# A change to a kernel

A Trainium2 kernel in raw Bass. Each change is traced through the code before it is run; then its result is given, and at the end why.

## The inputs

From the reference program:

~~~python
kernel_name = 'mk_vit_tower_d1_tok_img768_r4_ecd18a'
~~~

The reference program's inputs, by name, type and shape:

~~~text
x: float32 [2, 32, 128, 128]
L0_tok_conv_w: float32 [128, 32, 8, 8]
L0_tok_conv_b: float32 [128]
L0_tok_ln1_g: float32 [2, 128]
L0_tok_ln1_b: float32 [2, 128]
L0_tok_qkv_w: float32 [2, 128, 1536]
L0_tok_out_w: float32 [2, 512, 128]
L0_tok_out_b: float32 [2, 128]
L0_tok_ln2_g: float32 [2, 128]
L0_tok_ln2_b: float32 [2, 128]
L0_tok_ff1_w: float32 [2, 128, 512]
L0_tok_ff1_b: float32 [2, 512]
L0_tok_ff2_w: float32 [2, 512, 128]
L0_tok_ff2_b: float32 [2, 128]
L0_tok_lnf_g: float32 [128]
L0_tok_lnf_b: float32 [128]
L0_tok_head_w: float32 [128, 192]
L0_tok_head_b: float32 [192]
L0_attn_W_qkv: float32 [192, 576]
L0_attn_W_out: float32 [192, 192]
L0_attn_b_out: float32 [192]
L0_ffn_w_fc: float32 [768, 192]
L0_ffn_b_fc: float32 [768]
L0_ffn_w_proj: float32 [192, 768]
L0_ffn_b_proj: float32 [192]
L0_ffn_alpha_e: float32 [3]
L0_ffn_alpha_r: float32 [3]
~~~

## The kernel

This version passes the check below. Parts that the changes do not touch are left out, as marked.

~~~python
from contextlib import ExitStack
import numpy as np
import concourse.bass as bass
from concourse import mybir
F32 = mybir.dt.float32
F32R = mybir.dt.float32r
ALU = mybir.AluOpType
ACT = mybir.ActivationFunctionType
AX_X = mybir.AxisListType.X
P = 128
IMAGES, LAYERS = 2, 2
CHANNELS, SIDE, PATCH = 32, 128, 8
TOKENS = (SIDE // PATCH) ** 2
TILES = TOKENS // P
D = 128
KCONV = CHANNELS * PATCH * PATCH // P
HEADS, DH = 8, 64
INNER = HEADS * DH
PAIRS = INNER // P
FF = 512
FC = FF // P
E = 192
EC = 96
ECH = E // EC
EA, EB = 128, 64
HG = 6
KVW = EC + HG
H3, D3 = 12, 16
HMAX = 768
HC = HMAX // P
EMBED, RATIO = (96, 144, 192), (2, 3, 4)
MIX = len(EMBED) * len(RATIO)
SEG = 48
HSEG, ESEG = HMAX // SEG, E // SEG
EPS_LN, EPS_Z = 1e-5, 1e-6
STEPS = IMAGES * LAYERS
COL = {}
# ... lines 38 to 40 left out
NCOL = sum(n for _, n in COL.values())
# ... lines 42 to 45 left out
NROW = _at
GROW = 2 * D
CONV_AT = (0, 1, 4, 8, 12, KCONV)
CONV_PIECES = len(CONV_AT) - 1
def build(nc, small, convb, norm_rows0, norm_rows1, embed0, patches1, qkv_w, rest_w, rows, mix, fc_w, proj_w,
          head_w, aqkv_w, aout_w, out):
    with ExitStack() as ctx:
        def sb(name, shape, dt=F32):
            return ctx.enter_context(nc.sbuf_tensor(name, shape, dt))
        def sem(name):
            return ctx.enter_context(nc.semaphore(name))
        def per_image(name, shape, dt=F32):
            return [sb(f"{name}{i}", shape, dt) for i in range(IMAGES)]
        def parts(name, shape):
            return sb(f"{name}_hi", shape, F32R), sb(f"{name}_lo", shape, F32R)
        small_sb = sb("small_sb", [P, P + KVW + NCOL])
        ident = small_sb[:, 0:P]
        headmask = small_sb[0:EC, P:P + KVW]
        def col(name, n=0):
            at = P + KVW + COL[name][0] + n
            return small_sb[:, at:at + 1]
# ... lines 67 to 96 left out
        def outw(l, p):
            return restw[l][:, p * D:(p + 1) * D]
        def ff1w(l):
            return restw[l][:, PAIRS * D:PAIRS * D + FF]
        def ff2w(l, c):
            at = PAIRS * D + FF + c * D
            return restw[l][:, at:at + D]
        def bias_row(name, n=0, width=D):
            at = ROW[name] + n * width
            return rows_sb[:, at:at + width]
# ... lines 107 to 113 left out
        rstd = per_image("rstd", [P, TILES])
# ... lines 115 to 117 left out
        yT = per_image("yT", [P, TOKENS])
# ... lines 119 to 138 left out
        qk3e, qk3p, qk3 = (
            [spare[:, (3 * i + n) * wide:(3 * i + n + 1) * wide].rearrange("p (t n) -> p t n", t=TILES)
             for i in range(IMAGES)] for n in range(3))
# ... lines 142 to 156 left out
        bank = [ctx.enter_context(nc.psum_tensor(f"bank{i}", [P, 512], F32)) for i in range(8)]
        HROW_BANK = bank[6]
        CONV_BANK = [(bank[1], bank[5]), (bank[3], bank[6])]
        MIX_BANK = [bank[7], bank[0]]
        TURN1_BANK = [bank[4], bank[2], bank[3], bank[2]]
        TURN2_BANK = [bank[4], bank[6], bank[7], bank[4]]
        Q_BANK = [(bank[7], bank[1]), (bank[4], bank[3]), (bank[5], bank[1]), (bank[6], bank[2])]
        K_BANK = [(bank[5], bank[4]), (bank[6], bank[1]), (bank[3], bank[0]), (bank[3], bank[5])]
        KT_BANK = [(bank[2], bank[1]), (bank[0], bank[6]), (bank[4], bank[7]), (bank[5], bank[1])]
        QT_BANK = [(bank[5], bank[7]), (bank[0], bank[5]), (bank[3], bank[0]), (bank[7], bank[0])]
        ATT_BANK = [(bank[4], bank[3]), (bank[3], bank[7]), (bank[2], bank[2]), (bank[5], bank[2])]
        FF1_BANK = [(bank[4], bank[7]), (bank[0], bank[5]), (bank[4], bank[2]), (bank[5], bank[3])]
        FF2_BANK = [(bank[3], bank[0]), (bank[6], bank[4]), (bank[0], bank[7]), (bank[5], bank[4])]
        YK_BANK = [bank[4], bank[1], bank[4], bank[4]]
        VOUT_BANK = [(bank[2], bank[7]), (bank[1], bank[7])]
        CW_BANK = [bank[2], bank[6], bank[7], bank[3]]
        TURNF_BANK = [bank[6], bank[4]]
        HEAD_BANK = [bank[2], bank[7]]
        TURN3_BANK = [bank[2], bank[0]]
        TURN3_REST_BANK = [bank[7], bank[6]]
# ... lines 177 to 183 left out
        ATT3_BANK = [bank[2], bank[7]]
        QK3_BANK = [(bank[5], bank[1]), (bank[3], bank[7])]
        PROJ3_BANK = [(bank[0], bank[3]), (bank[4], bank[5])]
        FC3_BANK = [(bank[3], bank[2], bank[6]), (bank[5], bank[0], bank[0])]
        loaded = {n: sem(f"loaded_{n}") for n in (
            "aout", "aqkv", "cb", "embed0", "embed1", "embed2", "embed3", "embed4", "fc", "head",
            "mix", "patches1a", "patches1b", "proj", "qkv0k", "qkv0q", "qkv1", "rest0", "rest1",
            "rg", "rows", "small", "v0")}
        aqkv_weight_high, attention3_columns, attention3_ready, attention3_turned, attention_done, centred1 = (
            sem(n) for n in ("aqkv_weight_high", "attention3_columns", "attention3_ready", "attention3_turned", "attention_done", "centred1",))
        centred3, centred_last, coefficients_ready, context3_done, context3_ready, value_out_done = (
            sem(n) for n in ("centred3", "centred_last", "coefficients_ready", "context3_done", "context3_ready", "value_out_done",))
        value_out_ready_act, value_out_ready_dve, context_out_done, context_scaled_ready, conv_done, denominator3_ready = (
            sem(n) for n in ("value_out_ready_act", "value_out_ready_dve", "context_out_done", "context_scaled_ready", "conv_done", "denominator3_ready",))
        deviation1_ready, deviation2_ready, deviation3_ready, deviation4_ready, deviation_last_ready, fc3_done = (
            sem(n) for n in ("deviation1_ready", "deviation2_ready", "deviation3_ready", "deviation4_ready", "deviation_last_ready", "fc3_done",))
        ff1_done, ff1_weight_low, ff2_done, ff_in_high, ff_in_low, ff_in_ready = (
            sem(n) for n in ("ff1_done", "ff1_weight_low", "ff2_done", "ff_in_high", "ff_in_low", "ff_in_ready",))
        gelu3_ready, gelu_ready, h_and_proj_bias, h_mid, h_ready, head_done = (
            sem(n) for n in ("gelu3_ready", "gelu_ready", "h_and_proj_bias", "h_mid", "h_ready", "head_done",))
        head_in_ready, high3, high4, inverse3_ready, k_done, k_exp_ready = (
            sem(n) for n in ("head_in_ready", "high3", "high4", "inverse3_ready", "k_done", "k_exp_ready",))
        k_inverse_ready, k_max_ready, k_tokens_act, k_tokens_dve, k_turned, key_weight_high = (
            sem(n) for n in ("k_inverse_ready", "k_max_ready", "k_tokens_act", "k_tokens_dve", "k_turned", "key_weight_high",))
        key_weight_low0, keys_of_y_done, keys_of_y_ready_act, keys_of_y_ready_dve, last_turned, low3 = (
            sem(n) for n in ("key_weight_low0", "keys_of_y_done", "keys_of_y_ready_act", "keys_of_y_ready_dve", "last_turned", "low3",))
        low4, mean1_ready, mean2_ready, mean3_ready, mean4_ready, mean_last_ready = (
            sem(n) for n in ("low4", "mean1_ready", "mean2_ready", "mean3_ready", "mean4_ready", "mean_last_ready",))
        moments1_done, moments2_done, moments3_done, moments4_done, moments_done, moments_last_done = (
            sem(n) for n in ("moments1_done", "moments2_done", "moments3_done", "moments4_done", "moments_done", "moments_last_done",))
        normalised2, normalised4, numerators3_done, out3_done, out_ready, phi3_exp_ready = (
            sem(n) for n in ("normalised2", "normalised4", "numerators3_done", "out3_done", "out_ready", "phi3_exp_ready",))
        phi3_plus_one_ready, phi3_ready, proj3_done, proj_masks_ready, q3_columns, q3_turned = (
            sem(n) for n in ("phi3_plus_one_ready", "phi3_ready", "proj3_done", "proj_masks_ready", "q3_columns", "q3_turned",))
        q_columns_act, q_done, q_exp_ready, q_inverse_ready, q_max_ready, q_normalised = (
            sem(n) for n in ("q_columns_act", "q_done", "q_exp_ready", "q_inverse_ready", "q_max_ready", "q_normalised",))
        q_shifted, q_sum_ready, q_turned, qk3_done, query_weight_high, rest_high3 = (
            sem(n) for n in ("q_shifted", "q_sum_ready", "q_turned", "qk3_done", "query_weight_high", "rest_high3",))
        rest_high4, turned3, turned4, v3_done, v3_ready, x_and_ff2_bias = (
            sem(n) for n in ("rest_high4", "turned3", "turned4", "v3_done", "v3_ready", "x_and_ff2_bias",))
        x_mid, x_new, x_ready, xn_turned, y_high, y_low = (
            sem(n) for n in ("x_mid", "x_new", "x_ready", "xn_turned", "y_high", "y_low",))
        y_ready, y_turned = (
            sem(n) for n in ("y_ready", "y_turned",))
        consts_set = sem("consts_set")
        stored = sem("stored")
        block = ctx.enter_context(nc.Block())
        @block.sync
        def _(sp):
            def load(dst, src, name):
                sp.dma_start(dst, src).then_inc(loaded[name], 16)
            def load_embed(first, last, name):
                load(embed_sb[:, first:last, :], embed0[:, first:last, :], name)
            def load_patches(first, last, name):
                load(patches1_sb[:, first:last, :], patches1[:, first:last, :], name)
            def store(i, t):
                sp.dma_start(out[i, :, t, :], outs[i][:, t, :]).then_inc(stored, 16)
            load_embed(0, 1, "embed0")
            load_embed(1, 4, "embed1")
            load_embed(4, 8, "embed2")
# ... lines 244 to 273 left out
        def _(pe):
            def warm_up(dst, n):
                for _ in range(n):
                    mm = nc.tensor.matmul(dst[:, 0:E], ones[:, 0:P], ones[:], start=True, stop=True)
                return mm
            def conv(i, first, last):
                for c in range(first, last):
                    for t in range(TILES):
                        left = (embed_sb[:, c, D + t * P:D + (t + 1) * P] if i == 0
                                else patches1_sb[:, c, t * P:(t + 1) * P])
                        mm = nc.tensor.matmul(CONV_BANK[i][t][:, 0:D], left, embed_sb[:, c, 0:D],
                                              start=(c == 0), stop=False)
                return mm
            def conv_bias(i, t):
                return nc.tensor.matmul(CONV_BANK[i][t][:, 0:D], ones[:, 0:P], convb_sb[:], start=False, stop=True)
            def turn(dst, src):
                for t in range(TILES):
                    mm = nc.tensor.transpose(dst[:, t * P:(t + 1) * P], src[:, t, 0:D], ident)
                return mm
            def turn3(dst, dst_rest, src):
                for t in range(TILES):
                    nc.tensor.transpose(dst[:, t * P:(t + 1) * P], src[:, t, 0:EA], ident)
                    mm = nc.tensor.transpose(dst_rest[0:EB, t * P:(t + 1) * P], src[:, t, EA:E], ident)
                return mm
            def q_high(s, t):
                l, i = divmod(s, IMAGES)
                for part in range(2):
                    mm = nc.tensor.matmul(Q_BANK[s][t][:], yT_hi[i][:, t * P:(t + 1) * P],
                                          qkw_parts[l][part][:, 0:INNER], start=(part == 0), stop=False)
                return mm
            def q_low(s, t):
                l, i = divmod(s, IMAGES)
                return nc.tensor.matmul(Q_BANK[s][t][:], yT_lo[i][:, t * P:(t + 1) * P],
                                        qkw_parts[l][0][:, 0:INNER], start=False, stop=True)
            def k_high(s, c):
                l, i = divmod(s, IMAGES)
                for part in range(2):
                    mm = nc.tensor.matmul(K_BANK[s][c // 2][:, (c % 2) * TOKENS:(c % 2 + 1) * TOKENS],
                                          qkw_parts[l][part][:, INNER + c * P:INNER + (c + 1) * P], yT_hi[i][:],
                                          start=(part == 0), stop=False)
                return mm
            def k_low(s, c):
                l, i = divmod(s, IMAGES)
                return nc.tensor.matmul(K_BANK[s][c // 2][:, (c % 2) * TOKENS:(c % 2 + 1) * TOKENS],
                                        qkw_parts[l][0][:, INNER + c * P:INNER + (c + 1) * P], yT_lo[i][:],
                                        start=False, stop=True)
            def turn_k(s, t, half):
                for c in (2 * half, 2 * half + 1):
                    mm = nc.tensor.transpose(KT_BANK[s][t][:, c * P:(c + 1) * P], kexp[:, c, t * P:(t + 1) * P], ident)
                return mm
            def turn_q(s, t):
                for c in range(PAIRS):
                    mm = nc.tensor.transpose(QT_BANK[s][t][:, c * P:(c + 1) * P], qn[:, t, c * P:(c + 1) * P], ident)
                return mm
            def keys_of_y(s, t):
                return nc.tensor.matmul(YK_BANK[s][:], y[s % IMAGES][:, t, :], ktok[:, t, :],
                                        start=(t == 0), stop=(t == TILES - 1))
            def value_out(l):
                for p in range(PAIRS):
                    for odd in range(2):
                        rows = slice(odd * DH, (odd + 1) * DH)
                        at = 2 * INNER + p * P
                        mm = nc.tensor.matmul(VOUT_BANK[l][odd][:, p * D:(p + 1) * D], qkvw[l][rows, at:at + P],
                                              outw(l, p)[rows, :], start=True, stop=True)
                return mm
            def context_out(s, half):
                for p in (2 * half, 2 * half + 1):
                    for odd in range(2):
                        n = 2 * p + odd
                        mm = nc.tensor.matmul(CW_BANK[s][odd * DH:(odd + 1) * DH, p * D:(p + 1) * D],
                                              ykey[:, n * DH:(n + 1) * DH], vout[s // IMAGES][:, n, :],
                                              start=True, stop=True)
                return mm
            def attend(s, t, half):
                for c in (2 * half, 2 * half + 1):
                    mm = nc.tensor.matmul(ATT_BANK[s][t][:, 0:D], qT[:, t, c * P:(c + 1) * P], cw[:, c, :],
                                          start=(c == 0), stop=(c == PAIRS - 1))
                return mm
            def ff1_high(s, c):
                l, i = divmod(s, IMAGES)
                for part in range(2):
                    mm = nc.tensor.matmul(FF1_BANK[s][c // 2][:, (c % 2) * TOKENS:(c % 2 + 1) * TOKENS],
                                          ff1w_parts[l][part][:, c * P:(c + 1) * P], yT_hi[i][:],
                                          start=(part == 0), stop=False)
                return mm
            def ff1_low(s, c):
                l, i = divmod(s, IMAGES)
                return nc.tensor.matmul(FF1_BANK[s][c // 2][:, (c % 2) * TOKENS:(c % 2 + 1) * TOKENS],
                                        ff1w_parts[l][0][:, c * P:(c + 1) * P], yT_lo[i][:], start=False, stop=True)
            def ff2(s, c):
                for t in range(TILES):
                    mm = nc.tensor.matmul(FF2_BANK[s][t][:, 0:D], hid[:, c, t * P:(t + 1) * P],
                                          ff2w(s // IMAGES, c), start=(c == 0), stop=(c == FC - 1))
                return mm
            def mix_fc_masks():
                for c in range(ECH):
                    nc.tensor.matmul(MIX_BANK[0][:, c * HSEG:(c + 1) * HSEG], alpha_mask_e[:, c * P:(c + 1) * P],
                                     mask_hseg, start=True, stop=True)
                return nc.tensor.matmul(MIX_BANK[0][:, 128:128 + E], alpha[:], mask_e[:, 0:E], start=True, stop=True)
            def mix_proj_masks():
                for c in range(HC):
                    at = c * (ESEG + 1)
                    mm = nc.tensor.matmul(MIX_BANK[1][:, at:at + ESEG + 1], mask_h[:, c * P:(c + 1) * P],
                                          alpha_eseg[:], start=True, stop=True)
                return mm
            def head_offset():
                return nc.tensor.matmul(HROW_BANK[:, 0:E], lnf_b_wide, headw[:], start=True, stop=True)
            def head(i, t):
                return nc.tensor.matmul(HEAD_BANK[i][:, t * E:(t + 1) * E], yT[i][:, t * P:(t + 1) * P], headw[:],
                                        start=True, stop=True)
            def rows192(dst, i, t, at, stages):
                tile = slice(t * P, (t + 1) * P)
                if "high" in stages:
                    nc.tensor.matmul(dst, yT3_hi[i][:, tile], aqkvw_parts[0][:, 0, at], start=True, stop=False)
                    mm = nc.tensor.matmul(dst, yT3_hi[i][:, tile], aqkvw_parts[1][:, 0, at], start=False, stop=False)
                if "low" in stages:
                    nc.tensor.matmul(dst, yT3_lo[i][:, tile], aqkvw_parts[0][:, 0, at], start=False, stop=False)
                    nc.tensor.matmul(dst, yT3_rest[i][:, tile], aqkvw_parts[0][:, 1, at], start=False, stop=False)
                    mm = nc.tensor.matmul(dst, yT3_rest[i][:, tile], aqkvw_parts[1][:, 1, at], start=False, stop=True)
                return mm
            def qk3_high(i, t):
                return rows192(QK3_BANK[i][t][:, 0:2 * E], i, t, slice(0, 2 * E), ("high",))
            def qk3_low(i, t):
                return rows192(QK3_BANK[i][t][:, 0:2 * E], i, t, slice(0, 2 * E), ("low",))
            def v3_rows(i, t):
                return rows192(V3_BANK[i][:, t * E:(t + 1) * E], i, t, slice(2 * E, 3 * E), ("high", "low"))
            def context3(i):
                for c in range(ECH):
                    for t in range(TILES):
                        mm = nc.tensor.matmul(CTX3_BANK[i][0:EC, c * KVW:(c + 1) * KVW],
                                              qk3[i][:, t, E + c * EC:E + (c + 1) * EC], v3[i][:, t, c, :],
                                              start=(t == 0), stop=(t == TILES - 1))
                return mm
            def turn_heads(dst, src):
                for t in range(TILES):
                    for c in range(ECH):
                        at = c * TOKENS + t * P
                        mm = nc.tensor.transpose(dst[0:EC, at:at + P], src[:, t, c * EC:(c + 1) * EC], ident)
                return mm
            def numerators3(i):
                for t in range(TILES):
                    for c in range(ECH):
                        at = (t * ECH + c) * KVW
                        mm = nc.tensor.matmul(NUM3_BANK[i][:, at:at + KVW], qT3[i][:, c, t * P:(t + 1) * P],
                                              kv3[i][:, c, :], start=True, stop=True)
                return mm
            def attend3(i, t):
                for c in range(ECH):
                    mm = nc.tensor.matmul(ATT3_BANK[i][:, t * E:(t + 1) * E], attT3[i][:, c, t * P:(t + 1) * P],
                                          aoutw[:, c, :], start=(c == 0), stop=(c == ECH - 1))
                return mm
            def fc3(i, c):
                at = slice(c * P, (c + 1) * P)
                dst = FC3_BANK[i][c // 2][:, (c % 2) * TOKENS:(c % 2 + 1) * TOKENS]
                nc.tensor.matmul(dst, fcw_parts[0][:, 0, at], yT3_hi[i][:], start=True, stop=False)
                nc.tensor.matmul(dst, fcw_parts[1][:, 0, at], yT3_hi[i][:], start=False, stop=False)
                nc.tensor.matmul(dst, fcw_parts[0][:, 0, at], yT3_lo[i][:], start=False, stop=False)
                nc.tensor.matmul(dst, fcw_parts[0][:, 1, at], yT3_rest[i][:], start=False, stop=False)
                return nc.tensor.matmul(dst, fcw_parts[1][:, 1, at], yT3_rest[i][:], start=False, stop=True)
            def proj3(i, c, t):
                return nc.tensor.matmul(PROJ3_BANK[i][t][:, 0:E], hid3[i][:, c, t * P:(t + 1) * P], projw[:, c, :],
                                        start=(c == 0), stop=(c == HC - 1))
# ... lines 436 to 732 left out
            pe.wait_ge(centred_last, 2)
            turn(TURNF_BANK[0], xn[0]).then_inc(last_turned, 1)
            ff1_low(3, 2).then_inc(ff1_done, 1)
            ff1_high(3, 3)
            pe.wait_ge(head_in_ready, 1)
            head(0, 0).then_inc(head_done, 1)
            head(0, 1).then_inc(head_done, 1)
            ff1_low(3, 3).then_inc(ff1_done, 1)
            pe.wait_ge(gelu_ready, 14)
            ff2(3, 0).then_inc(ff2_done, 1)
            ff2(3, 1).then_inc(ff2_done, 1)
            pe.wait_ge(gelu_ready, 15)
            ff2(3, 2).then_inc(ff2_done, 1)
            pe.wait_ge(gelu_ready, 16)
            ff2(3, 3).then_inc(ff2_done, 1)
            pe.wait_ge(centred3, 2)
            turn3(TURN3_BANK[0], TURN3_REST_BANK[0], xn[0]).then_inc(turned3, 1)
            pe.wait_ge(high3, 1)
            qk3_high(0, 0)
            qk3_high(0, 1)
            pe.wait_ge(low3, 1)
            qk3_low(0, 0).then_inc(qk3_done, 1)
            pe.wait_ge(centred_last, 4)
            turn(TURNF_BANK[1], xn[1]).then_inc(last_turned, 1)
            qk3_low(0, 1).then_inc(qk3_done, 1)
            pe.wait_ge(head_in_ready, 2)
            head(1, 0).then_inc(head_done, 1)
            head(1, 1).then_inc(head_done, 1)
            v3_rows(0, 0).then_inc(v3_done, 1)
            v3_rows(0, 1).then_inc(v3_done, 1)
            pe.wait_ge(phi3_ready, 2)
            turn_heads(Q3_BANK[0], qk3[0]).then_inc(q3_turned, 1)
            pe.wait_ge(v3_ready, 2)
            context3(0).then_inc(context3_done, 1)
            pe.wait_ge(centred3, 4)
            pe.wait_ge(q3_columns, 1)
            turn3(TURN3_BANK[1], TURN3_REST_BANK[1], xn[1]).then_inc(turned3, 1)
            pe.wait_ge(context3_ready, 2)
            numerators3(0).then_inc(numerators3_done, 1)
            pe.wait_ge(high3, 2)
            qk3_high(1, 0)
            pe.wait_ge(low3, 2)
            qk3_low(1, 0).then_inc(qk3_done, 1)
            qk3_high(1, 1)
            pe.wait_ge(attention3_ready, 2)
            turn_heads(AT3_BANK[0], att3[0]).then_inc(attention3_turned, 1)
            qk3_low(1, 1).then_inc(qk3_done, 1)
            pe.wait_ge(attention3_columns, 1)
            pe.wait_ge(loaded["aout"], 16)
            attend3(0, 0).then_inc(out3_done, 1)
            attend3(0, 1).then_inc(out3_done, 1)
            v3_rows(1, 0).then_inc(v3_done, 1)
            v3_rows(1, 1).then_inc(v3_done, 1)
            pe.wait_ge(phi3_ready, 4)
            turn_heads(Q3_BANK[1], qk3[1]).then_inc(q3_turned, 1)
            pe.wait_ge(v3_ready, 4)
            context3(1).then_inc(context3_done, 1)
            pe.wait_ge(normalised4, 2)
            pe.wait_ge(q3_columns, 2)
            turn3(TURN4_BANK[0], TURN4_REST_BANK[0], xn[0]).then_inc(turned4, 1)
            pe.wait_ge(context3_ready, 4)
            numerators3(1).then_inc(numerators3_done, 1)
# ... lines 795 to 853 left out
        def _(dve):
            def moments(i, t, src):
                return nc.vector.bn_stats(stats[i][:, t, 0:6], src)
            def moments3(i, t):
                return nc.vector.bn_stats(stats3[i][:, t, 0:6], h[i][:, t, :])
            def mean_and_variance(i, t, of):
                return nc.vector.bn_aggr(mv[i][:, t, :], of[i][:, t, :])
            def centre_and_gain(s, t):
                l, i = divmod(s, IMAGES)
                return nc.vector.scalar_tensor_tensor(out=xg[i][:, t, :], in0=x[i][:, t, :], scalar=mv[i][:, t, 0:1],
                                                      in1=norm_rows_sb[l][:, 0:D], op0=ALU.subtract, op1=ALU.mult)
            def scale_and_offset(s, t):
                l, i = divmod(s, IMAGES)
                return nc.vector.scalar_tensor_tensor(out=y[i][:, t, :], in0=xg[i][:, t, :], scalar=rstd[i][:, t:t + 1],
                                                      in1=norm_rows_sb[l][:, D:2 * D], op0=ALU.mult, op1=ALU.add)
            def normalise(i, t, src, width):
                return nc.vector.tensor_scalar(xn[i][:, t, 0:width], src[i][:, t, 0:width], mv[i][:, t, 0:1],
                                               rstd[i][:, t:t + 1], ALU.subtract, ALU.mult)
            def centre(i, t, src, width):
                return nc.vector.tensor_scalar(xn[i][:, t, 0:width], src[i][:, t, 0:width], mv[i][:, t, 0:1], None,
                                               ALU.subtract)
            def widen_offset():
                return nc.vector.tensor_scalar(lnf_b_wide, ones[:, 0:P], col("lnf_b"), None, ALU.mult)
            def head_row_ready():
                return nc.vector.tensor_tensor(head_row[:], HROW_BANK[:, 0:E], bias_row("head_b", 0, E), ALU.add)
            def low_part(lo, exact, hi):
                return nc.vector.tensor_tensor(lo, exact, hi.bitcast(F32), ALU.subtract)
            def affine_high_part(s):
                l, i = divmod(s, IMAGES)
                return nc.vector.tensor_scalar(yT_hi[i][:], TURN2_BANK[s][:, 0:TOKENS], col("ln2_g", l),
                                               col("ln2_b", l), ALU.mult, ALU.add)
            def qk_low_part(l, half):
                at = slice(half * INNER, (half + 1) * INNER)
                return low_part(qkw_parts[l][1][:, at], qkvw[l][:, at], qkw_parts[l][0][:, at])
            def k_max(s, b):
                i = s % IMAGES
                return nc.vector.tensor_reduce(nkmax[i][:, 2 * b:2 * b + 2],
                                               K_BANK[s][b][:].rearrange("p (c t) -> p c t", c=2), AX_X, ALU.max,
                                               negate=True)
            def by_head(row):
                return row.rearrange("p (h d) -> p h d", h=HEADS)
            def q_max(s, t):
                return nc.vector.tensor_reduce(nqmax[s % IMAGES][:, t, :], by_head(Q_BANK[s][t][:]), AX_X, ALU.max,
                                               negate=True)
            def q_shift(s, t):
                return nc.vector.tensor_tensor(by_head(q[:, t, :]), by_head(Q_BANK[s][t][:]),
                                               nqmax[s % IMAGES][:, t, :].unsqueeze(2).to_broadcast([P, HEADS, DH]),
                                               ALU.add)
            def q_sum(s, t):
                return nc.vector.tensor_reduce(qsum[s % IMAGES][:, t, :], by_head(q[:, t, :]), AX_X, ALU.add)
            def q_inverse_sum(s, t):
                return nc.vector.reciprocal(rqsum[s % IMAGES][:, t, :], qsum[s % IMAGES][:, t, :])
            def k_inverse_sum(s):
                return nc.vector.reciprocal(rksum[s % IMAGES][:], ksum[s % IMAGES][:])
            def evict(dst, src):
                return nc.vector.tensor_copy(dst, src)
            def value_out_even(l):
                return nc.vector.tensor_scalar(vout[l][:, 0::2, :],
                                               VOUT_BANK[l][0][:].rearrange("p (c d) -> p c d", c=PAIRS),
                                               DH ** -0.5, None, ALU.mult)
            def add_attention(s, t):
                i = s % IMAGES
                return nc.vector.tensor_tensor(x[i][:, t, :], ATT_BANK[s][t][:, 0:D], xb[i][:, t, :], ALU.add)
            def add_ff(s, t):
                i = s % IMAGES
                return nc.vector.tensor_tensor(x[i][:, t, :], FF2_BANK[s][t][:, 0:D], xb[i][:, t, :], ALU.add)
            def mixing_coefficients():
                nc.vector.tensor_scalar(alpha[:], ones[0:MIX, 0:P], alpha_e, alpha_r, ALU.mult, ALU.mult)
                nc.vector.tensor_scalar(alpha_mask_e[:], mask_e, alpha_e, alpha_r, ALU.mult, ALU.mult)
                nc.vector.tensor_scalar(alpha_eseg[:, 0:ESEG], mask_eseg, alpha_e, alpha_r, ALU.mult, ALU.mult)
                return nc.vector.tensor_scalar(alpha_eseg[:, ESEG:], ones[0:MIX, 0:1], alpha_e, alpha_r, ALU.mult,
                                               ALU.mult)
            def head_rows(i, t):
                return nc.vector.scalar_tensor_tensor(out=h[i][:, t, :], in0=HEAD_BANK[i][:, t * E:(t + 1) * E],
                                                      scalar=rstd[i][:, t:t + 1], in1=head_row[:], op0=ALU.mult,
                                                      op1=ALU.add)
            def high_part3(i, bankof):
                return nc.vector.tensor_copy(yT3_hi[i][:], bankof[:, 0:TOKENS])
            def low_part3(i, bankof):
                return low_part(yT3_lo[i][:], bankof[:, 0:TOKENS], yT3_hi[i][:])
            def rest_low_part3(i, bankof):
                return low_part(yT3_rest[i][EB:P, :], bankof[0:EB, 0:TOKENS], yT3_rest[i][0:EB, :])
            def phi3_max(i, t):
                return nc.vector.scalar_tensor_tensor(out=qk3[i][:, t, :], in0=qk3e[i][:, t, :], scalar=1.0,
                                                      in1=qk3p[i][:, t, :], op0=ALU.min, op1=ALU.max)
            def context3_view(i):
                return CTX3_BANK[i][0:EC, 0:ECH * KVW].rearrange("p (c e) -> p c e", c=ECH)
            def context3_masked(i):
                return nc.vector.tensor_tensor(kv3[i][:, :, 0:EC], context3_view(i)[:, :, 0:EC],
                                               headmask[:, 0:EC].unsqueeze(1).to_broadcast([EC, ECH, EC]), ALU.mult)
            def context3_sums(i):
                return nc.vector.scalar_tensor_tensor(out=kv3[i][:, :, EC:KVW], in0=context3_view(i)[:, :, EC:KVW],
                                                      scalar=1.0,
                                                      in1=headmask[:, EC:KVW].unsqueeze(1).to_broadcast([EC, ECH, HG]),
                                                      op0=ALU.add, op1=ALU.mult)
            def num3(i):
                return NUM3_BANK[i][:, 0:TILES * ECH * KVW].rearrange("p (n e) -> p n e", e=KVW)
            def denominator3(i):
                return nc.vector.tensor_scalar(den3[i][:].rearrange("p t (c h) -> p (t c) h", c=ECH),
                                               num3(i)[:, :, EC:KVW], EPS_Z, None, ALU.add)
            def inverse3(i):
                return nc.vector.reciprocal(z3[i][:], den3[i][:])
            def attention3(i, t):
                return nc.vector.tensor_tensor(
                    att3[i][:, t, :].rearrange("p (c h d) -> p c h d", c=ECH, d=D3),
                    num3(i)[:, ECH * t:ECH * (t + 1), 0:EC].rearrange("p c (h d) -> p c h d", d=D3),
                    z3[i][:, t, :].rearrange("p (c h) -> p c h", c=ECH).unsqueeze(3).to_broadcast([P, ECH, HG, D3]),
                    ALU.mult)
            def add_attention3(i, t):
                return nc.vector.tensor_tensor(h[i][:, t, :], ATT3_BANK[i][:, t * E:(t + 1) * E], hb[i][:, t, :],
                                               ALU.add)
            def add_ff3(i, t):
                return nc.vector.tensor_tensor(outs[i][:, t, :], PROJ3_BANK[i][t][:, 0:E], hb[i][:, t, :], ALU.add)
            nc.vector.memset(ones[:], 1.0).then_inc(consts_set, 1)
            nc.vector.memset(minus_half[:], -0.5).then_inc(consts_set, 1)
# ... lines 969 to 1282 left out
            moments(1, 0, x[1][:, 0, :]).then_inc(moments_last_done, 1)
            dve.wait_ge(x_new, 8)
            moments(1, 1, x[1][:, 1, :]).then_inc(moments_last_done, 1)
            dve.wait_ge(turned3, 1)
            high_part3(0, TURN3_BANK[0]).then_inc(high3, 1)
            dve.wait_ge(rest_high3, 1)
            rest_low_part3(0, TURN3_REST_BANK[0])
            dve.wait_ge(high3, 1)
            low_part3(0, TURN3_BANK[0]).then_inc(low3, 1)
            mean_and_variance(1, 0, stats).then_inc(mean_last_ready, 1)
            mean_and_variance(1, 1, stats).then_inc(mean_last_ready, 1)
            dve.wait_ge(mean_last_ready, 3)
            centre(1, 0, x, D).then_inc(centred_last, 1)
            dve.wait_ge(mean_last_ready, 4)
            centre(1, 1, x, D).then_inc(centred_last, 1)
            dve.wait_ge(phi3_plus_one_ready, 1)
            phi3_max(0, 0).then_inc(phi3_ready, 1)
            dve.wait_ge(head_done, 4)
            dve.wait_ge(deviation_last_ready, 2)
            head_rows(1, 0).then_inc(h_ready, 1)
            dve.wait_ge(h_ready, 3)
            moments3(1, 0).then_inc(moments3_done, 1)
            dve.wait_ge(phi3_exp_ready, 2)
            phi3_max(0, 1).then_inc(phi3_ready, 1)
            head_rows(1, 1).then_inc(h_ready, 1)
            dve.wait_ge(moments3_done, 3)
            mean_and_variance(1, 0, stats3).then_inc(mean3_ready, 1)
            dve.wait_ge(h_ready, 4)
            moments3(1, 1).then_inc(moments3_done, 1)
            dve.wait_ge(moments3_done, 4)
            mean_and_variance(1, 1, stats3).then_inc(mean3_ready, 1)
            centre(1, 0, h, E).then_inc(centred3, 1)
            dve.wait_ge(mean3_ready, 4)
            centre(1, 1, h, E).then_inc(centred3, 1)
            dve.wait_ge(context3_done, 1)
            context3_masked(0).then_inc(context3_ready, 1)
            context3_sums(0).then_inc(context3_ready, 1)
            dve.wait_ge(turned3, 2)
            high_part3(1, TURN3_BANK[1]).then_inc(high3, 1)
            dve.wait_ge(rest_high3, 2)
            rest_low_part3(1, TURN3_REST_BANK[1])
            dve.wait_ge(high3, 2)
            low_part3(1, TURN3_BANK[1]).then_inc(low3, 1)
            dve.wait_ge(numerators3_done, 1)
            denominator3(0).then_inc(denominator3_ready, 1)
            dve.wait_ge(denominator3_ready, 1)
            inverse3(0).then_inc(inverse3_ready, 1)
            dve.wait_ge(inverse3_ready, 1)
            attention3(0, 0).then_inc(attention3_ready, 1)
            attention3(0, 1).then_inc(attention3_ready, 1)
            dve.wait_ge(phi3_exp_ready, 3)
            phi3_max(1, 0).then_inc(phi3_ready, 1)
            dve.wait_ge(phi3_plus_one_ready, 4)
            phi3_max(1, 1).then_inc(phi3_ready, 1)
            dve.wait_ge(out3_done, 2)
            add_attention3(0, 0).then_inc(h_mid, 1)
            add_attention3(0, 1).then_inc(h_mid, 1)
            dve.wait_ge(h_mid, 1)
            moments3(0, 0).then_inc(moments4_done, 1)
            dve.wait_ge(h_mid, 2)
            moments3(0, 1).then_inc(moments4_done, 1)
            dve.wait_ge(moments4_done, 1)
            mean_and_variance(0, 0, stats3).then_inc(mean4_ready, 1)
            dve.wait_ge(moments4_done, 2)
            mean_and_variance(0, 1, stats3).then_inc(mean4_ready, 1)
            dve.wait_ge(deviation4_ready, 1)
            normalise(0, 0, h, E).then_inc(normalised4, 1)
            normalise(0, 1, h, E).then_inc(normalised4, 1)
# ... lines 1351 to 1355 left out
            dve.wait_ge(rest_high4, 1)
            rest_low_part3(0, TURN4_REST_BANK[0])
            dve.wait_ge(high4, 1)
            low_part3(0, TURN4_BANK[0]).then_inc(low4, 1)
            dve.wait_ge(numerators3_done, 2)
            denominator3(1).then_inc(denominator3_ready, 1)
# ... lines 1362 to 1382 left out
            dve.wait_ge(rest_high4, 2)
            rest_low_part3(1, TURN4_REST_BANK[1])
            dve.wait_ge(high4, 2)
            low_part3(1, TURN4_BANK[1]).then_inc(low4, 1)
            dve.wait_ge(proj3_done, 11)
            dve.wait_ge(h_and_proj_bias, 1)
# ... lines 1389 to 1397 left out
        def _(act):
            def evict(dst, src):
                return nc.scalar.activation(dst, src, ACT.Copy)
            def affine(i, bankof, g, b):
                return nc.scalar.activation(yT[i][:], bankof[:, 0:TOKENS], ACT.Identity, bias=b, scale=g)
            def gain(i, bankof):
                return nc.scalar.activation(yT[i][:], bankof[:, 0:TOKENS], ACT.Copy, scale=col("lnf_g"))
            def k_exp(s, c):
                i = s % IMAGES
                return nc.scalar.activation(kexp[:, c, :], K_BANK[s][c // 2][:, (c % 2) * TOKENS:(c % 2 + 1) * TOKENS],
                                            ACT.Exp, bias=nkmax[i][:, c:c + 1], accum_out=ksum[i][:, c:c + 1])
            def q_exp(s, t):
                return nc.scalar.activation(q[:, t, :], q[:, t, :], ACT.Exp)
            def value_out_odd(l):
                return nc.scalar.activation(vout[l][:, 1::2, :],
                                            VOUT_BANK[l][1][:].rearrange("p (c d) -> p c d", c=PAIRS),
                                            ACT.Copy, scale=DH ** -0.5)
            def context_scaled(s, c):
                return nc.scalar.activation(cw[:, c, :], CW_BANK[s][:, c * D:(c + 1) * D], ACT.Copy,
                                            scale=rksum[s % IMAGES][:, c:c + 1])
            def gelu(s, c):
                return nc.scalar.activation(hid[:, c, :], FF1_BANK[s][c // 2][:, (c % 2) * TOKENS:(c % 2 + 1) * TOKENS],
                                            ACT.Gelu, bias=col("ff1_b", s // IMAGES * FC + c))
            def copy_fc_masks():
                nc.scalar.activation(fc_mix[:].rearrange("p c s -> p (c s)"), MIX_BANK[0][:, 0:ECH * HSEG], ACT.Copy)
                return nc.scalar.activation(projb[:], MIX_BANK[0][:, 128:128 + E], ACT.Copy)
            def copy_proj_masks():
                return nc.scalar.activation(proj_mix[:].rearrange("p c s -> p (c s)"),
                                            MIX_BANK[1][:, 0:HC * (ESEG + 1)], ACT.Copy)
            def phi3_exp(i, t):
                return nc.scalar.activation(qk3e[i][:, t, :], QK3_BANK[i][t][:, 0:2 * E], ACT.Exp,
                                            scale=rstd[i][:, t:t + 1])
            def phi3_plus_one(i, t):
                return nc.scalar.activation(qk3p[i][:, t, :], QK3_BANK[i][t][:, 0:2 * E], ACT.Identity,
                                            bias=ones[:, 0:1], scale=rstd[i][:, t:t + 1])
            def v3_to_sbuf(i, t):
                return nc.scalar.activation(v3[i][:, t, :, 0:EC],
                                            V3_BANK[i][:, t * E:(t + 1) * E].rearrange("p (n e) -> p n e", e=EC),
                                            ACT.Copy, scale=rstd[i][:, t:t + 1])
            def gelu3(i, c):
                src = FC3_BANK[i][c // 2][:, (c % 2) * TOKENS:(c % 2 + 1) * TOKENS]
                return nc.scalar.activation(hid3[i][:, c, :], src, ACT.Gelu_apprx_tanh, bias=fcb[:, c:c + 1])
# ... lines 1440 to 1509 left out
            act.wait_ge(ff_in_high, 1)
            affine(0, TURN2_BANK[0], col("ln2_g", 0), col("ln2_b", 0)).then_inc(ff_in_ready, 1)
            act.wait_ge(ff1_done, 2)
            gelu(0, 0).then_inc(gelu_ready, 1)
# ... lines 1514 to 1517 left out
            act.wait_ge(ff_in_high, 2)
            affine(1, TURN2_BANK[1], col("ln2_g", 0), col("ln2_b", 0)).then_inc(ff_in_ready, 1)
            act.wait_ge(ff1_done, 6)
            gelu(1, 0).then_inc(gelu_ready, 1)
# ... lines 1522 to 1574 left out
            act.wait_ge(ff_in_high, 3)
            affine(0, TURN2_BANK[2], col("ln2_g", 1), col("ln2_b", 1)).then_inc(ff_in_ready, 1)
            evict(fcw_parts[0][:, 0, :], fcw[:, 0, :])
            evict(fcw_parts[0][:, 1, :], fcw[:, 1, :])
# ... lines 1579 to 1583 left out
            gelu(2, 3).then_inc(gelu_ready, 1)
            act.wait_ge(ff_in_high, 4)
            affine(1, TURN2_BANK[3], col("ln2_g", 1), col("ln2_b", 1)).then_inc(ff_in_ready, 1)
            act.wait_ge(last_turned, 1)
            gain(0, TURNF_BANK[0]).then_inc(head_in_ready, 1)
            gelu(3, 0).then_inc(gelu_ready, 1)
            gelu(3, 1).then_inc(gelu_ready, 1)
            act.wait_ge(ff1_done, 16)
            gelu(3, 2).then_inc(gelu_ready, 1)
            gelu(3, 3).then_inc(gelu_ready, 1)
            act.wait_ge(turned3, 1)
            evict(yT3_rest[0][0:EB, :], TURN3_REST_BANK[0][0:EB, 0:TOKENS]).then_inc(rest_high3, 1)
            act.wait_ge(qk3_done, 1)
            act.wait_ge(deviation3_ready, 1)
            phi3_exp(0, 0).then_inc(phi3_exp_ready, 1)
            act.wait_ge(last_turned, 2)
            gain(1, TURNF_BANK[1]).then_inc(head_in_ready, 1)
            phi3_plus_one(0, 0).then_inc(phi3_plus_one_ready, 1)
            act.wait_ge(qk3_done, 2)
            phi3_plus_one(0, 1).then_inc(phi3_plus_one_ready, 1)
            phi3_exp(0, 1).then_inc(phi3_exp_ready, 1)
            act.wait_ge(v3_done, 2)
            v3_to_sbuf(0, 0).then_inc(v3_ready, 1)
            v3_to_sbuf(0, 1).then_inc(v3_ready, 1)
            act.wait_ge(q3_turned, 1)
            evict(qT3[0].rearrange("p c t -> p (c t)"), Q3_BANK[0][0:EC, 0:ECH * TOKENS]).then_inc(q3_columns, 1)
            act.wait_ge(turned3, 2)
            evict(yT3_rest[1][0:EB, :], TURN3_REST_BANK[1][0:EB, 0:TOKENS]).then_inc(rest_high3, 1)
            act.wait_ge(qk3_done, 3)
            act.wait_ge(deviation3_ready, 2)
            phi3_plus_one(1, 0).then_inc(phi3_plus_one_ready, 1)
            phi3_exp(1, 0).then_inc(phi3_exp_ready, 1)
            act.wait_ge(attention3_turned, 1)
            evict(attT3[0].rearrange("p c t -> p (c t)"), AT3_BANK[0][0:EC, 0:ECH * TOKENS]).then_inc(attention3_columns, 1)
            act.wait_ge(qk3_done, 4)
            phi3_exp(1, 1).then_inc(phi3_exp_ready, 1)
            phi3_plus_one(1, 1).then_inc(phi3_plus_one_ready, 1)
            act.wait_ge(v3_done, 4)
            v3_to_sbuf(1, 0).then_inc(v3_ready, 1)
            v3_to_sbuf(1, 1).then_inc(v3_ready, 1)
# ... lines 1624 to 1650 left out
        def _(pool):
            def inverse_deviation(i):
                return nc.gpsimd.tensor_tensor(rstd[i][:], mv[i][:, :, 1], minus_half[:], ALU.pow)
            def low_part(lo, exact, hi):
                return nc.gpsimd.tensor_tensor(lo, exact, hi.bitcast(F32), ALU.subtract)
            def qk_low_part(l, half):
                at = slice(half * INNER, (half + 1) * INNER)
                return low_part(qkw_parts[l][1][:, at], qkvw[l][:, at], qkw_parts[l][0][:, at])
            def add_row(i, row):
                return nc.gpsimd.tensor_tensor(xb[i][:], x[i][:], row.unsqueeze(1).to_broadcast([P, TILES, D]),
                                               ALU.add)
            def add_row3(i, row):
                return nc.gpsimd.tensor_tensor(hb[i][:], h[i][:], row.unsqueeze(1).to_broadcast([P, TILES, E]),
                                               ALU.add)
            def normalise_q(s, t):
                return nc.gpsimd.tensor_tensor(
                    qn[:, t, :].rearrange("p (h d) -> p h d", h=HEADS), q[:, t, :].rearrange("p (h d) -> p h d", h=HEADS),
                    rqsum[s % IMAGES][:, t, :].unsqueeze(2).to_broadcast([P, HEADS, DH]), ALU.mult)
            def mix_biases():
                b_fc = small_sb[:, P + KVW + COL["b_fc"][0]:P + KVW + COL["b_fc"][0] + HC]
                nc.gpsimd.tensor_tensor(fcb[:], proj_mix[:, :, ESEG], b_fc, ALU.mult)
                return nc.gpsimd.tensor_tensor(projb[:], projb[:], bias_row("b_proj", 0, E), ALU.mult)
            def mix_fc(c):
                view = fcw[:, c, :].rearrange("p (s n) -> p s n", n=SEG)
                return nc.gpsimd.tensor_tensor(view, view, fc_mix[:, c, :].unsqueeze(2).to_broadcast([P, HSEG, SEG]),
                                               ALU.mult)
            def mix_proj():
                for c in range(HC):
                    view = projw[:, c, :].rearrange("p (s n) -> p s n", n=SEG)
                    last = nc.gpsimd.tensor_tensor(view, view,
                                                   proj_mix[:, c, 0:ESEG].unsqueeze(2).to_broadcast([P, ESEG, SEG]),
                                                   ALU.mult)
                return last
# ... lines 1684 to 1712 left out
            pool.wait_ge(ff_in_ready, 1)
            low_part(yT_lo[0][:], yT[0][:], yT_hi[0][:]).then_inc(ff_in_low, 1)
            add_row(0, bias_row("ff2_b", 0)).then_inc(x_and_ff2_bias, 1)
            pool.wait_ge(mean2_ready, 4)
# ... lines 1717 to 1719 left out
            pool.wait_ge(ff_in_ready, 2)
            low_part(yT_lo[1][:], yT[1][:], yT_hi[1][:]).then_inc(ff_in_low, 1)
            pool.wait_ge(mean1_ready, 6)
            inverse_deviation(0).then_inc(deviation1_ready, 1)
# ... lines 1724 to 1743 left out
            pool.wait_ge(ff_in_ready, 3)
            low_part(yT_lo[0][:], yT[0][:], yT_hi[0][:]).then_inc(ff_in_low, 1)
            add_row(0, bias_row("ff2_b", 1)).then_inc(x_and_ff2_bias, 1)
            pool.wait_ge(mean2_ready, 8)
            inverse_deviation(1).then_inc(deviation2_ready, 1)
            pool.wait_ge(ff_in_ready, 4)
            low_part(yT_lo[1][:], yT[1][:], yT_hi[1][:]).then_inc(ff_in_low, 1)
            pool.wait_ge(mean_last_ready, 2)
            inverse_deviation(0).then_inc(deviation_last_ready, 1)
            add_row(1, bias_row("ff2_b", 1)).then_inc(x_and_ff2_bias, 1)
            low_part(fcw_parts[1][0:EB, 1, :], fcw[0:EB, 1, :], fcw_parts[0][0:EB, 1, :])
            pool.wait_ge(mean3_ready, 2)
            inverse_deviation(0).then_inc(deviation3_ready, 1)
            add_row3(0, bias_row("b_out", 0, E))
            pool.wait_ge(mean_last_ready, 4)
            inverse_deviation(1).then_inc(deviation_last_ready, 1)
            pool.wait_ge(mean3_ready, 4)
            inverse_deviation(1).then_inc(deviation3_ready, 1)
            low_part(fcw_parts[1][:, 0, :], fcw[:, 0, :], fcw_parts[0][:, 0, :])
            add_row3(1, bias_row("b_out", 0, E))
# ... lines 1764 to 1771 left out
def _chunks(w, rows):
    return np.ascontiguousarray(w.reshape(w.shape[0] // rows, rows, w.shape[1]).transpose(1, 0, 2))
def _rows192(w):
    return np.stack([w[0:EA], np.concatenate([w[EA:E], w[EA:E]])], axis=1)
def kernel(**inputs):
# ... lines 1777 to 1779 left out
    T = "L0_tok_"
# ... lines 1781 to 1806 left out
    alpha_r = np.tile(a["L0_ffn_alpha_r"], len(EMBED))[:, None]
# ... lines 1808 to 1817 left out
    args = {k: nc.dram_tensor(f"in_{k}", v.shape, F32, kind="ExternalInput").ap() for k, v in host.items()}
    out = nc.dram_tensor("out_tokens", (IMAGES, P, TILES, E), F32, kind="ExternalOutput").ap()
# ... lines 1820 to 1824 left out
~~~

## The check

Each version is built for the chip and then run in the instruction-level simulator with its race detector on. The run must end, and the outputs must be finite and agree with the reference within bounds. A version can fail by a data race, a semaphore race, a deadlock, NaN or inf, wrong values, a read of memory that it has not written, or a refusal by the build. The simulator fills memory that was never written with NaN and refuses most reads of bytes that still belong to an earlier tile.

## Change 1, to the kernel above

~~~diff
--- before.py
+++ after.py
@@ -752,14 +752,14 @@
             qk3_high(0, 1)
             pe.wait_ge(low3, 1)
             qk3_low(0, 0).then_inc(qk3_done, 1)
+            qk3_low(0, 1).then_inc(qk3_done, 1)
+            v3_rows(0, 0).then_inc(v3_done, 1)
             pe.wait_ge(centred_last, 4)
             turn(TURNF_BANK[1], xn[1]).then_inc(last_turned, 1)
-            qk3_low(0, 1).then_inc(qk3_done, 1)
+            v3_rows(0, 1).then_inc(v3_done, 1)
             pe.wait_ge(head_in_ready, 2)
             head(1, 0).then_inc(head_done, 1)
             head(1, 1).then_inc(head_done, 1)
-            v3_rows(0, 0).then_inc(v3_done, 1)
-            v3_rows(0, 1).then_inc(v3_done, 1)
             pe.wait_ge(phi3_ready, 2)
             turn_heads(Q3_BANK[0], qk3[0]).then_inc(q3_turned, 1)
             pe.wait_ge(v3_ready, 2)
@@ -771,11 +771,11 @@
             numerators3(0).then_inc(numerators3_done, 1)
             pe.wait_ge(high3, 2)
             qk3_high(1, 0)
-            pe.wait_ge(low3, 2)
-            qk3_low(1, 0).then_inc(qk3_done, 1)
             qk3_high(1, 1)
             pe.wait_ge(attention3_ready, 2)
             turn_heads(AT3_BANK[0], att3[0]).then_inc(attention3_turned, 1)
+            pe.wait_ge(low3, 2)
+            qk3_low(1, 0).then_inc(qk3_done, 1)
             qk3_low(1, 1).then_inc(qk3_done, 1)
             pe.wait_ge(attention3_columns, 1)
             pe.wait_ge(loaded["aout"], 16)
@@ -933,6 +933,11 @@
                 return low_part(yT3_lo[i][:], bankof[:, 0:TOKENS], yT3_hi[i][:])
             def rest_low_part3(i, bankof):
                 return low_part(yT3_rest[i][EB:P, :], bankof[0:EB, 0:TOKENS], yT3_rest[i][0:EB, :])
+            def gain(i, bankof):
+                return nc.vector.tensor_scalar(yT[i][:], bankof[:, 0:TOKENS], col("lnf_g"), None, ALU.mult)
+            def phi3_plus_one(i, t):
+                return nc.vector.tensor_scalar(qk3p[i][:, t, :], QK3_BANK[i][t][:, 0:2 * E], rstd[i][:, t:t + 1], 1.0,
+                                               ALU.mult, ALU.add)
             def phi3_max(i, t):
                 return nc.vector.scalar_tensor_tensor(out=qk3[i][:, t, :], in0=qk3e[i][:, t, :], scalar=1.0,
                                                       in1=qk3p[i][:, t, :], op0=ALU.min, op1=ALU.max)
@@ -1295,15 +1300,20 @@
             centre(1, 0, x, D).then_inc(centred_last, 1)
             dve.wait_ge(mean_last_ready, 4)
             centre(1, 1, x, D).then_inc(centred_last, 1)
+            dve.wait_ge(deviation3_ready, 1)
+            dve.wait_ge(phi3_exp_ready, 1)
+            phi3_plus_one(0, 0).then_inc(phi3_plus_one_ready, 1)
+            dve.wait_ge(last_turned, 2)
+            gain(1, TURNF_BANK[1]).then_inc(head_in_ready, 1)
             dve.wait_ge(phi3_plus_one_ready, 1)
             phi3_max(0, 0).then_inc(phi3_ready, 1)
+            dve.wait_ge(phi3_plus_one_ready, 2)
+            phi3_max(0, 1).then_inc(phi3_ready, 1)
             dve.wait_ge(head_done, 4)
             dve.wait_ge(deviation_last_ready, 2)
             head_rows(1, 0).then_inc(h_ready, 1)
             dve.wait_ge(h_ready, 3)
             moments3(1, 0).then_inc(moments3_done, 1)
-            dve.wait_ge(phi3_exp_ready, 2)
-            phi3_max(0, 1).then_inc(phi3_ready, 1)
             head_rows(1, 1).then_inc(h_ready, 1)
             dve.wait_ge(moments3_done, 3)
             mean_and_variance(1, 0, stats3).then_inc(mean3_ready, 1)
@@ -1319,17 +1329,17 @@
             context3_sums(0).then_inc(context3_ready, 1)
             dve.wait_ge(turned3, 2)
             high_part3(1, TURN3_BANK[1]).then_inc(high3, 1)
-            dve.wait_ge(rest_high3, 2)
-            rest_low_part3(1, TURN3_REST_BANK[1])
-            dve.wait_ge(high3, 2)
-            low_part3(1, TURN3_BANK[1]).then_inc(low3, 1)
             dve.wait_ge(numerators3_done, 1)
             denominator3(0).then_inc(denominator3_ready, 1)
             dve.wait_ge(denominator3_ready, 1)
             inverse3(0).then_inc(inverse3_ready, 1)
+            dve.wait_ge(rest_high3, 2)
+            rest_low_part3(1, TURN3_REST_BANK[1])
             dve.wait_ge(inverse3_ready, 1)
             attention3(0, 0).then_inc(attention3_ready, 1)
             attention3(0, 1).then_inc(attention3_ready, 1)
+            dve.wait_ge(high3, 2)
+            low_part3(1, TURN3_BANK[1]).then_inc(low3, 1)
             dve.wait_ge(phi3_exp_ready, 3)
             phi3_max(1, 0).then_inc(phi3_ready, 1)
             dve.wait_ge(phi3_plus_one_ready, 4)
@@ -1596,12 +1606,9 @@
             act.wait_ge(qk3_done, 1)
             act.wait_ge(deviation3_ready, 1)
             phi3_exp(0, 0).then_inc(phi3_exp_ready, 1)
-            act.wait_ge(last_turned, 2)
-            gain(1, TURNF_BANK[1]).then_inc(head_in_ready, 1)
-            phi3_plus_one(0, 0).then_inc(phi3_plus_one_ready, 1)
             act.wait_ge(qk3_done, 2)
+            phi3_exp(0, 1).then_inc(phi3_exp_ready, 1)
             phi3_plus_one(0, 1).then_inc(phi3_plus_one_ready, 1)
-            phi3_exp(0, 1).then_inc(phi3_exp_ready, 1)
             act.wait_ge(v3_done, 2)
             v3_to_sbuf(0, 0).then_inc(v3_ready, 1)
             v3_to_sbuf(0, 1).then_inc(v3_ready, 1)
~~~

### Trace

1. The diff, in order.
 - PE, image 0: `qk3_low(0, 1)` (bank 1) and `v3_rows(0, 0)` (`V3_BANK[0]`) move before the wait `centred_last, 4` and `turn(TURNF_BANK[1], xn[1])` (bank 4). `v3_rows(0, 1)` moves before `head_in_ready, 2`.
 - PE, image 1: the wait `low3, 2` and `qk3_low(1, 0)` (bank 3) move behind `turn_heads(AT3_BANK[0], att3[0])`.
 - DVE gains `gain` (reads bank 4, writes `yT[1]`) and `phi3_plus_one` (reads bank 5, writes `qk3p[0][:, 0, :]`).
 - DVE program: both are issued, incrementing `head_in_ready` and `phi3_plus_one_ready`; `phi3_max(0, 1)` moves up behind `phi3_plus_one_ready, 2`, and its wait `phi3_exp_ready, 2` goes.
 - DVE, image 1: `rest_low_part3(1, ...)` (bank 6) and `low_part3(1, ...)` (bank 0) move later.
 - ACT loses the wait `last_turned, 2`, `gain(1)` and `phi3_plus_one(0, 0)`; `phi3_exp(0, 1)` now precedes `phi3_plus_one(0, 1)`.

2. Can PE starve? `qk3_low(0, 1)` needs `low3` 1, already waited for. `v3_rows(0, 0)` uses the same `yT3` parts, including `yT3_rest`; the lower half's write precedes `low_part3` on DVE. `turn` follows DVE's two `centre(1, ...)` calls, which come before DVE's new waits. PE therefore reaches `last_turned` 2 and DVE can run `gain`. The definition of `V3_BANK` is left out, so the bank's earlier users are not judged.

3. Are the new DVE operands legal? `gain` takes one PSUM tensor, a [P,1] scalar and writes fp32 SBUF. `phi3_plus_one` takes bank 5 [128, 384] fp32, a pointer scalar and an immediate. One PSUM input each, so both are legal. `rstd[0]` is ready: Pool's `deviation3_ready` 1 needs `mean3_ready` 2, and DVE waits for it.

4. Do ACT and DVE meet in a bank? ACT's `phi3_exp(0, 0)` reads bank 5; DVE waits `phi3_exp_ready, 1` before reading it. ACT then reads bank 1 for tile 1, while DVE reads banks 5 and 4. These are different banks, so no collision arises.

5. `head_in_ready` now has two incrementing engines. ACT's `gain(0)` gives 1; PE waits for that 1 before the second `turn`, which gives `last_turned` 2, which releases DVE's `gain(1)`. The second increment cannot precede the first. Closed by `dve.wait_ge(last_turned, 2)`.

6. `phi3_plus_one_ready` also has two incrementing engines. On DVE: wait `phi3_exp_ready` 1, `phi3_plus_one(0, 0)` +1, wait `last_turned` 2, `gain`, wait `phi3_plus_one_ready, 1`. On ACT: `phi3_exp(0, 0)` gives `phi3_exp_ready` 1, wait `qk3_done` 2, `phi3_exp(0, 1)`, `phi3_plus_one(0, 1)` +1. Is anything ordering the two increments? ACT waits on nothing from DVE after `phi3_exp_ready` 1; `qk3_done` 2 comes from PE, now even before the wait on `centred_last` 4. DVE waits on nothing ACT signals after its tile 1 work. They are concurrent: the value can become 1 through either engine.

7. What does the value 1 guard? `phi3_max(0, 0)` reads `qk3p[0][:, 0, :]`, written by DVE's own `phi3_plus_one(0, 0)`. The Trainium skill's VectorE page says the DRAIN does not make a same-engine read after write safe in general and that a semaphore does. If ACT's tile 1 increment arrives first, the wait passes without attesting DVE's write. The intervening `gain` may make the timing benign, but the wait remains one that different increments can meet.

8. Does 2 suffice for `phi3_max(0, 1)`? Two increments mean both tiles; ACT's exp of tile 1 precedes its plus-one in the strict FIFO. Later increments, 3 and 4, need `qk3_done` 3, which lies behind PE's wait `phi3_ready, 2`, hence behind this wait. Only value 1 is ambiguous.

9. Image 1: PE waits `attention3_ready` 2 before `low3` 2. DVE reaches `attention3` after `numerators3_done` 1, which PE already issued, and `rest_high3` 2 follows `turned3` 2. ACT waits `qk3_done` 3 before `attention3_turned`, and PE issues `qk3_low(1, 0)` without needing ACT. No cycle. `AT3_BANK[0]` is left out; `rest_low_part3(1)` reads bank 6 before `attention3_ready`, while bank 0 is read after it, so that overlap stays unjudged.

10. Weighing: no deadlock or illegal operand appears. The unordered increments of `phi3_plus_one_ready` by ACT and DVE, against DVE's wait for 1, exist on every schedule. The forecast is a semaphore race there, with a data race on an unseen bank less likely.

Verdict before the run: it fails with a semaphore race (chance of passing: 7 in 100).

### Result

The version failed with a semaphore race.

~~~text
SemaphoreRace: DVE (I-1177) waits for semaphore $195 phi3_plus_one_ready >= 1, which can be met by Activation (I-1439) (incremented it to 1) and also by DVE (I-1173) (incremented it to 2): on hardware the wait may pass after either.
~~~

## Trying a fix

Steps 6 and 7 found this fault: I-1439 is ACT's `phi3_plus_one(0, 1)`, I-1173 DVE's `phi3_plus_one(0, 0)`, I-1177 the wait for 1 on semaphore $195. The repair makes that wait count both increments, needing 2 before `phi3_max(0, 0)`; the second wait becomes redundant.

~~~diff
--- before.py
+++ after.py
@@ -1306,7 +1306,6 @@
             dve.wait_ge(last_turned, 2)
             gain(1, TURNF_BANK[1]).then_inc(head_in_ready, 1)
-            dve.wait_ge(phi3_plus_one_ready, 1)
+            dve.wait_ge(phi3_plus_one_ready, 2)
             phi3_max(0, 0).then_inc(phi3_ready, 1)
-            dve.wait_ge(phi3_plus_one_ready, 2)
             phi3_max(0, 1).then_inc(phi3_ready, 1)
             dve.wait_ge(head_done, 4)
~~~

Both unordered increments are now counted, and increment 3 lies behind PE's wait for `phi3_ready` 2, after this wait. ACT reaches its tile 1 increment through `qk3_done` 2 without DVE's maximum, so no cycle forms. The remaining risk is a hidden bank race: `low_part3(1, ...)` reads bank 0 after `attention3`, and the definitions of `AT3_BANK` and `V3_BANK` are left out. A pass is the likelier result. Chance of passing: 84 in 100.

The patched version passed the check.

The pass confirms that the wait for 2 removes the reported race and that no bank race followed; the patched version was not run on a chip. The patch cures the fault but adds more order than needed: `phi3_max(0, 0)` now waits for Activation's tile 1 work too, which gives up that overlap. Activation could instead wait for `phi3_ready` 1 before `phi3_plus_one(0, 1)`, with DVE's wait for 1 kept; that adds an order in the other direction, and it was not run. The forecast's bank risk rested on left-out lines.

## Why change 1 failed

The rule that decides the case: an increment that a wait does not count is safe when it is ordered after the wait, or after the increments that the wait counted. Here neither order existed for a wait for 1. A wait for 2 counts both. The message shows the rule at work. Before change 1, Activation made all four increments in its own order, so each value named one write.

On a chip harm is unlikely (not run). The writer and `phi3_max(0, 0)` share DVE's queue with `gain(1, TURNF_BANK[1])` between them, and the Trainium skill's VectorE page reports that one intervening DVE op removed the measured stale read. Without that op the early pass would expose the read.

The trace in hindsight. Step 6 decided it, with step 7 on what the value 1 should attest. Step 8 rightly left only value 1 ambiguous, and the patch rests on that.

Step 9 is false in "PE issues `qk3_low(1, 0)` without needing ACT": that matmul waits for `low3` 2, which on DVE follows `rest_high3` 2, an Activation increment. Activation issues that evict before its wait `qk3_done` 3, so the absence of a cycle stands.

Steps 2 and 9 left `V3_BANK` and `AT3_BANK` open on left-out lines. The patched version keeps the moved matmuls and passed, so the check finds no fault there. Step 10's possible data race did not appear.

To carry over. When some of a semaphore's increments move to another engine, list for each wait value every increment that could reach it first. Each increment that the wait does not count should be ordered after the wait, or after the increments that it counts. A wait for the full count may be sound while a wait for 1 is not.
